# A change to a kernel

A Trainium2 kernel in raw Bass. Each change is traced through the code before it is run; then its result is given, and at the end why.

## The inputs

From the reference program:

~~~python
kernel_name = 'mk_perceiver_d1_seqx_r4_199f71'
~~~

The reference program's inputs, by name, type and shape:

~~~text
x: float32 [32, 64, 512]
ctx_2048: float32 [32, 256, 512]
mask_BxS2_bk0: bool [32, 256]
L0_attn_wq_a_w: float32 [384, 512]
L0_attn_wq_a_b: float32 [384]
L0_attn_q_norm_w: float32 [384]
L0_attn_wq_b_w: float32 [3072, 384]
L0_attn_wq_b_b: float32 [3072]
L0_attn_wkv_a_w: float32 [192, 512]
L0_attn_wkv_a_b: float32 [192]
L0_attn_kv_norm_w: float32 [128]
L0_attn_wkv_b_w: float32 [4096, 128]
L0_attn_wo_w: float32 [512, 2048]
L0_attn_wo_b: float32 [512]
L0_ffn_gate_w: float32 [512, 8]
L0_ffn_up_w: float32 [512, 2048]
L0_ffn_down_w: float32 [2048, 512]
L0_ffn_expert_weight: float32 [512, 512]
L0_ffn_ln_gamma: float32 [512]
L0_ffn_ln_beta: float32 [512]
~~~

## The kernel

This version passes the check below. Parts that the changes do not touch are left out, as marked.

~~~python
from contextlib import ExitStack
import concourse.bass as bass
from concourse import mybir
F32 = mybir.dt.float32
F32R = mybir.dt.float32r
BF16 = mybir.dt.bfloat16
U8 = mybir.dt.uint8
U16 = mybir.dt.uint16
ALU = mybir.AluOpType
ACT = mybir.ActivationFunctionType
AX_X = mybir.AxisListType.X
P = 128
BATCH, SEQ, HID, CTX = 32, 64, 512, 256
TOK = BATCH * SEQ
PAIRS = TOK // P
KH = HID // P
HEADS, QLR, KVLR, NOPE, ROPE, VD = 16, 384, 128, 128, 64, 128
KQ = QLR // P
QKD = NOPE + ROPE
ZW = QLR + KVLR + ROPE
HP = HEADS // 2
VECTORS = HEADS + KQ
# ... lines 23 to 45 left out
        self.nc, self.stage, self.at, self.end = nc, stage, at, end
# ... lines 47 to 54 left out
RAW_A, RAW_B = 2 * HEADS * P + KQ * WQ_COLS + 6 * HID, 10 * HID
OVER_X = 10
class Memory:
    def __init__(self, nc):
        def at(name, shape, offset, dt=F32):
# ... lines 60 to 72 left out
        wq, wvo = room([P, KQ, WQ_COLS]), room([P, HEADS, HID])
# ... lines 74 to 76 left out
        self.wq_raw = self.raw[:, 2 * HEADS * P:2 * HEADS * P + KQ * WQ_COLS].rearrange("p (k n) -> p k n", k=KQ)
        self.out_raw = self.raw[:, 2 * HEADS * P + KQ * WQ_COLS:].rearrange("p (h n) -> p h n", h=HEADS)
        unit = [P, 6 * HEADS // 4 * 32]
        self.sc, self.pT_hi = at("sc", unit, base), at("pT_hi", unit, base, F32R)
        self.pT, self.pT_lo = at("pT", unit, base + room(unit)), at("pT_lo", unit, base + room(unit), F32R)
        self.oT_hi = at("oT_hi", [P, HEADS // 4, 4 * P], base + half, F32R)
        self.wq_lo = at("wq_lo", [P, KQ, WQ_COLS], base + 2 * half, F32R)
# ... lines 84 to 90 left out
        self.wq_hi = at("wq_hi", [P, KQ, WQ_COLS], ctx, F32R)
        self.wvo_hi = at("wvo_hi", [P, HEADS, HID], ctx + wq, F32R)
        a = ctx + wq + wvo
        self.after = (a, end)
# ... lines 95 to 101 left out
        quad, part, z_in = 4 * tile, KH // 2 * room([P, 4 * P]), room([P, 4, ZW + ROPE])
# ... lines 103 to 119 left out
        self.xnT = (xnT_hi, xnT_lo[:, :, 0:part // 4].rearrange("p a (k n) -> p a k n", k=KH // 2))
# ... lines 121 to 130 left out
def stage_x(nc, ctx, A, scratch, mem, banks, w):
    sb, pair = mem.rest, mem.rest.pair
    x_all = nc.alloc_sbuf_tensor_at("x_x_all", [P, PAIRS, HID], F32, offset=mem.x_tiles)
    RING = 4
# ... lines 135 to 168 left out
    b_turn0, b_turn1, b_score, b_prob, b_read = banks.turn0, banks.turn1, banks.score, banks.prob, banks.read
    b_z = [banks.z0, banks.z1]
    s = {n: ctx.enter_context(nc.semaphore("x_" + n)) for n in (
# ... lines 172 to 175 left out
        "scored maxed exped inverted validated p_turned pT "
# ... lines 177 to 183 left out
    ZH = ZW // 2
# ... lines 185 to 194 left out
    def sync(sp):
# ... lines 196 to 199 left out
        def load_ctxT(p):
            if p >= RING:
                sp.wait_ge(s["scored"], p - RING + 1)
# ... lines 203 to 307 left out
    def scalar(act):
        a = nc.scalar
        flat = "p k n -> p (k n)"
        def norm(k, p, dst, src):
            act.wait_ge(s[f"shift{k}"], p + 1)
            act.wait_ge(s[f"turned{k}"], p)
            a.activation(dst[:], src, ACT.Identity, scale=rstd[k][:], bias=shift[k][:]).then_inc(s[f"norm{k}"], 1)
        def turned0(p):
            act.wait_ge(s["turned0"], p + 1)
            act.wait_ge(s["scored"], p)
# ... lines 318 to 323 left out
        def exp(p):
            act.wait_ge(s["maxed"], p + 1)
            act.wait_ge(s["p_turned"], p)
            act.wait_ge(s["validated"], p)
            a.activation(probs[:], b_score[:, 0:CTX], ACT.Exp, bias=negmax[:], accum_out=esum[:]).then_inc(s["exped"], 1)
        def turned_probs(p):
            act.wait_ge(s["p_turned"], p + 1)
# ... lines 331 to 365 left out
    def vector(dve):
# ... lines 367 to 386 left out
        def latent_var(p):
            dve.wait_ge(s["q_rstd"], p)
            dve.wait_ge(s["squared"], 2 * (p + 1))
            for n, width in enumerate((QLR, KVLR)):
# ... lines 391 to 401 left out
        def maximum(p):
            dve.wait_ge(s["scored"], p + 1)
            dve.wait_ge(s["validated"], p)
            v.tensor_reduce(negmax[:], b_score[:, 0:CTX], AX_X, ALU.max, negate=True).then_inc(s["maxed"], 1)
        def validate(p):
            dve.wait_ge(s["exped"], p + 1)
            v.reciprocal(rinv[:], esum[:]).then_inc(s["inverted"], 1)
            dve.wait_ge(s["inverted"], p + 1)
            dve.wait_ge(s["maxed"], p + 1)
# ... lines 411 to 419 left out
        def bias(p, par):
            for n in range(2):
# ... lines 422 to 427 left out
                cols = slice(ZH * n, ZH * n + ZH)
                v.tensor_tensor(zb[:, par, cols], b_z[n][:, 0:ZH], qkv_b[:, cols], ALU.add).then_inc(s["z_biased"], 1)
# ... lines 430 to 456 left out
    def tensor(pe):
# ... lines 458 to 470 left out
        def project(p, par):
            (xnT1_hi, xnT1_lo) = xnT1[par]
            pe.wait_ge(s["xT1_lo"], p + 1)
            if isinstance(p, int) and p == 0:
                pe.wait_ge(s["w_lo"], 1)
            for n in range(2):
                pe.wait_ge(s["z_biased"], 2 * p)
                cols = slice(ZH * n, ZH * n + ZH)
                for k in range(KH):
                    mm = mm3(nc, b_z[n][:, 0:ZH], (xnT1_hi[:, k], xnT1_lo[:, k]), (w_hi[:, k, cols], w_lo[:, k, cols]),
                             k == 0, k == KH - 1)
                mm.then_inc(s["z_made"], 1)
        def score(p):
            pe.wait_ge(s["xT0"], p + 1)
            pe.wait_ge(s["exped"], p)
# ... lines 486 to 490 left out
            for k in range(KH):
                if p == 0 and k % 2 == 0:
                    pe.wait_ge(s[f"ctxT_first{k // 2}"], 16)
                for b in range(2):
                    rows = slice(SEQ * b, SEQ * b + SEQ)
                    mm = t.matmul(b_score[rows, 0:CTX], xnT0[:, k, rows], ctxT[:, p % RING, k, CTX * b:CTX * b + CTX],
                                  start=False, stop=k == KH - 1)
            mm.then_inc(s["scored"], 1)
        def read(p):
# ... lines 500 to 503 left out
            for c in range(chunks):
                for b in range(2):
                    rows = slice(SEQ * b, SEQ * b + SEQ)
                    mm = t.matmul(b_read[rows], pT[:, c, rows], ctx_in[:, p % RING, chunks * b + c],
                                  start=c == 0, stop=c == chunks - 1)
            mm.then_inc(s["read"], 1)
        def slot(p, par):
# ... lines 511 to 519 left out
            if has(p - 3):
                project(p - 3, 1 - par)
            pe.wait_ge(s["exped"], p + 1)
            pe.wait_ge(s["pT"], p)
            turn(b_prob, probs, CTX // P).then_inc(s["p_turned"], 1)
# ... lines 525 to 529 left out
        return dict(read=read, project=project, turn1=turn1)
# ... lines 531 to 538 left out
def stage_m(nc, ctx, A, scratch, mem, banks, w, x):
    NP_COLS = HEADS * NOPE
    T4 = 4
    TT = T4 * P
    GROUPS = PAIRS // T4
    HU = 4
    UNITS = HEADS // HU
    PE_COLS = HU * ROPE
    QB = SEQ // 2
    BLOCKS = 6 * HU
    PARTS = P // QB
    def sem_set(names):
        return {n: ctx.enter_context(nc.semaphore("m_" + n)) for n in names.split()}
    wq_hi, wq_lo, wvo_hi, wvo_lo = mem.wq_hi, mem.wq_lo, mem.wvo_hi, mem.wvo_lo
    q_bias, rope_bias, ident, causal = mem.q_bias, mem.rope_bias, mem.ident, mem.causal
    load, low, sb = mem.loads, mem.low, Area(nc, "m", *mem.after)
    z_in = load("z_in", [P, T4, ZW + ROPE])
    wo_b = load("wo_b", [P, HID])
    by_sin, swapped = low("by_sin", [P, TT]), low("swapped", [P, TT])
    cos, sin = low("cos", [P, 2 * P]), low("sin", [P, 2 * P])
    tops, mx, adds, es, rs = (low(n, [P, 2, 3, HU]) for n in "tops mx adds es rs".split())
    x1 = sb("x1", [P, T4, HID])
    oT_lo = sb("oT_lo", [P, HU, TT], F32R)
    kv_hi, kv_lo = sb.pair("kv", [P, T4, KVLR])
    keys_all = sb("keys", [P, 2, T4, PARTS, QB])
    qT = sb("qT", [P, HU, TT])
    qpe = sb("qpe", [P, HU // 2, TT])
    zT_hi, zT_lo = sb.pair("zT", [P, KQ, TT])
    sc, pT, pT_hi, pT_lo, oT_hi = mem.sc, mem.pT, mem.pT_hi, mem.pT_lo, mem.oT_hi
    def by_part(name):
        return scratch[name].rearrange("(g c t k) d -> g c k t d", c=PARTS, t=T4, k=QB)
    def part(c):
        return slice(QB * c, QB * c + QB)
    z_t = by_part("z")
    z_loaded = ctx.enter_context(nc.semaphore("m_z_loaded"))
    Z_LOADS = 32 * PARTS
    def load_z(sp, g):
        for c in range(PARTS):
            sp.dma_start(z_in[part(c), :, 0:ZW], z_t[g, c]).then_inc(z_loaded, 16)
            sp.dma_start(z_in[part(c), :, ZW:ZW + ROPE], z_t[g, c][:, :, QLR + KVLR:ZW]).then_inc(z_loaded, 16)
    b_q, b_s, b_w, b_r = ([banks.z0, banks.z1], [banks.turn0, banks.free], [banks.score, banks.prob], [banks.turn1, banks.read])
    b_o = b_q + b_r
    s = sem_set("x1_loaded x1_biased tables x2_stored setup consts "
                "zq_turned zq_hi zq_lo k_turned0 k_turned1 k_done kv_hi kv_lo rope_made by_sin swapped by_cos "
                "qpe_done q_made q_done scored s_turned masked maxed topped shifted exped added totalled inverted normed p_turned "
                "pT_hi pT_lo "
                "pv oT_hi oT_lo projected x2_done")
    x1_t, x2_t = by_part("x1"), by_part("x2")
    SCALE = float(QKD) ** -0.5
    def slots(eng, slot):
        for n in range(UNITS):
            slot(0, n, n)
        with eng.Fori(1, GROUPS - 1) as g:
            for n in range(UNITS):
                slot(g, n, g * UNITS + n)
        for n in range(UNITS - 1):
            slot(GROUPS - 1, n, UNITS * (GROUPS - 1) + n)
    def runs(g, n, lag=0):
        if not isinstance(g, int):
            return True
        u = UNITS * g + n - lag
        return 0 <= u < UNITS * GROUPS
    def has_next(g):
        return not isinstance(g, int) or g + 1 < GROUPS
    def of_part(oT, c):
        return oT[:].rearrange("p h (t c q) -> p c t h q", t=T4, c=PARTS)[:, c]
    def sync(sp):
        def load_tables():
            sp.dma_start(cos[:], A["rope_cos_turned"]).then_inc(s["tables"], 16)
            sp.dma_start(sin[:], A["rope_sin_turned"]).then_inc(s["tables"], 16)
            sp.dma_start(wo_b[:], bcast_rows(A["L0_attn_wo_b"])).then_inc(s["tables"], 16)
        def first_z():
            for par in range(2):
                sp.wait_ge(x["s"][f"z_stored{par}"], 32)
            load_z(sp, 0)
        def store_x2(g):
            sp.wait_ge(s["x2_done"], T4 * UNITS * (g + 1))
            for c in range(PARTS):
                sp.dma_start(x2_t[g, c], x1[part(c)]).then_inc(s["x2_stored"], 16)
        def swap(u):
            for m in range(HU // 2):
                sp.wait_ge(s["by_sin"], 2 * u + m + 1)
                sp.wait_ge(s["qpe_done"], 2 * u + m)
                for quad in range(4):
                    to, of = slice(32 * quad, 32 * quad + 32), slice(32 * (quad ^ 1), 32 * (quad ^ 1) + 32)
                    sp.dma_start(swapped[to], by_sin[of]).then_inc(s["swapped"], 16)
        def load_x1(g):
            for c in range(PARTS):
                sp.dma_start(x1[part(c)], x1_t[g, c]).then_inc(s["x1_loaded"], 16)
        def slot(g, n, u, z_read):
# ... lines 629 to 636 left out
            if n == 1 and runs(g, n, UNITS):
                store_x2(g - 1)
                sp.wait_ge(s["x2_stored"], 16 * PARTS * g)
# ... lines 640 to 644 left out
    def gpsimd(pool):
# ... lines 646 to 648 left out
        for c in range(PARTS):
            rows = causal[part(c)].rearrange("p (h k) -> p h k", k=QB)
            q.affine_select(out=rows, in_=rows, compare_op=ALU.is_ge, fill=-BIG, base=0,
                            pattern=[[0, HU], [-1, QB]], channel_multiplier=1).then_inc(s["consts"], 1)
        pool.wait_ge(s["consts"], PARTS)
        def rope_add(u, m):
            pool.wait_ge(s["by_cos"], 2 * u + m + 1)
            pool.wait_ge(s["swapped"], 64 * (2 * u + m + 1))
            q.tensor_tensor(qpe[:, m], qpe[:, m], swapped[:], ALU.add).then_inc(s["qpe_done"], 1)
        def bias_x1(g):
            pool.wait_ge(s["x1_loaded"], 16 * PARTS * (g + 1))
            for j in range(T4):
                q.tensor_tensor(x1[:, j], x1[:, j], wo_b[:], ALU.add).then_inc(s["x1_biased"], 1)
        def mask(u):
            pool.wait_ge(s["s_turned"], 2 * (u + 1))
            own = sc[:].rearrange("p (b w n) -> p b w n", b=2, w=3)[:, :, 0::2]
            q.tensor_tensor(own, own, causal[:].unsqueeze(1).unsqueeze(1).broadcast_to([P, 2, 2, HU * QB]),
                            ALU.add).then_inc(s["masked"], 1)
        def norm(u):
            pool.wait_ge(s["inverted"], u + 1)
            e = sc[:].rearrange("p (n k) -> p n k", k=QB)
            q.tensor_tensor(e, e, rs[:].rearrange("p b w h -> p (b w h)").unsqueeze(2).broadcast_to([P, BLOCKS, QB]),
                            ALU.mult).then_inc(s["normed"], 1)
        def slot(g, n, u):
            if runs(g, n, 1):
                mask(u - 1)
            rope_add(u, 0)
            if runs(g, n, 1):
                norm(u - 1)
            rope_add(u, 1)
            if n == 1:
                bias_x1(g)
        def groups():
            pool.wait_ge(s["tables"], 48)
            slots(pool, slot)
        return dict(groups=groups, rope_add=rope_add, mask=mask, norm=norm)
    def scalar(act):
        a = nc.scalar
        def latent(g, j):
            act.wait_ge(s["zq_turned"], T4 * g + j + 1)
            act.wait_ge(s["q_made"], 4 * UNITS * g)
            act.wait_ge(s["rope_made"], 2 * UNITS * g)
            a.copy(zT_hi[:, :, P * j:P * j + P],
                   b_r[j % 2][:, 0:KQ * P].rearrange("p (k n) -> p k n", k=KQ)).then_inc(s["zq_hi"], 1)
        def keys(g, half, bank):
            act.wait_ge(s[f"k_turned{half}"], g + 1)
            act.wait_ge(s["scored"], UNITS * g)
            a.copy(keys_all[:, :, 2 * half:2 * half + 2].rearrange("p x j b k -> p x (j b k)"),
                   bank[:].rearrange("p (x n) -> p x n", x=2)).then_inc(s["k_done"], 1)
        def values(g):
            act.wait_ge(z_loaded, Z_LOADS * (g + 1))
            act.wait_ge(s["pv"], UNITS * g)
            a.copy(kv_hi[:], z_in[:, :, QLR:QLR + KVLR]).then_inc(s["kv_hi"], 1)
# ... lines 702 to 708 stand in the diff
            act.wait_ge(s["pv"], u)
            a.copy(pT_hi[:], pT[:]).then_inc(s["pT_hi"], 1)
        def out(u):
            act.wait_ge(s["pv"], u + 1)
            act.wait_ge(s["projected"], T4 * u)
            for c in (2, 3, 0, 1):
                a.copy(of_part(oT_hi, c), b_o[c][:].rearrange("p (t h q) -> p t h q", t=T4, h=HU)).then_inc(s["oT_hi"], 1)
        def exp(u):
            act.wait_ge(s["shifted"], u + 1)
            a.activation(sc[:], sc[:], ACT.Exp, scale=SCALE).then_inc(s["exped"], 1)
        def slot(g, n, u, values_hi):
            head = isinstance(u, int)
            if runs(g, n, 1):
                exp(u - 1)
            for h in range(HU):
                q_part(n, u, h)
            if head and u == 0:
                for j in range(2):
                    values_hi(HEADS - w.LATE + j)
            if runs(g, n, 1):
                probs(u - 1)
            if n == 3 and has_next(g):
                for j in range(2):
                    latent(g + 1, j)
            if head and u == 1:
                for j in range(2, w.LATE):
                    values_hi(HEADS - w.LATE + j)
            if n == 3 and has_next(g):
                for j in range(2, T4):
                    latent(g + 1, j)
            if runs(g, n, 1):
                out(u - 1)
            if n == 0:
                values(g)
            if n == 3 and has_next(g):
                for half in range(2):
                    keys(g + 1, half, b_w[half])
        return dict(latent=latent, keys=keys, exp=exp,
                    groups=lambda values_hi: slots(act, lambda g, n, u: slot(g, n, u, values_hi)), q_part=q_part,
                    probs=probs, out=out)
    def vector(dve):
        v = nc.vector
        def split(lo, src, hi, done):
            v.tensor_tensor(lo, src, hi.bitcast(F32), ALU.subtract).then_inc(done, 1)
        def latent(g, j):
            dve.wait_ge(s["zq_hi"], T4 * g + j + 1)
            split(zT_lo[:, :, P * j:P * j + P], b_r[j % 2][:, 0:KQ * P].rearrange("p (k n) -> p k n", k=KQ),
                  zT_hi[:, :, P * j:P * j + P], s["zq_lo"])
        def values(g):
            dve.wait_ge(s["kv_hi"], g + 1)
            split(kv_lo[:], z_in[:, :, QLR:QLR + KVLR], kv_hi[:], s["kv_lo"])
        def rotate(n, u, m):
            def times(table, dst, done):
                v.scalar_tensor_tensor(dst.rearrange("p (b q) -> p b q", b=2),
                                       b_r[m][:].rearrange("p (b q) -> p b q", b=2),
                                       rope_bias[:, HU // 2 * n + m:HU // 2 * n + m + 1],
                                       table[:].unsqueeze(1).broadcast_to([P, 2, 2 * P]), ALU.add, ALU.mult).then_inc(s[done], 1)
            dve.wait_ge(s["rope_made"], 2 * u + m + 1)
            dve.wait_ge(s["swapped"], 64 * (2 * u + m))
            times(sin, by_sin[:], "by_sin")
            dve.wait_ge(s["scored"], u)
            times(cos, qpe[:, m], "by_cos")
        def probs(u):
            dve.wait_ge(s["pT_hi"], u + 1)
            split(pT_lo[:], pT[:], pT_hi[:], s["pT_lo"])
        def out(u, half):
            for b in range(2):
                c = 2 * half + b
                dve.wait_ge(s["oT_hi"], 4 * u + 2 * (1 - half) + b + 1)
# ... lines 778 to 787 stand in the diff
            v.transpose(pT[:], sc[:]).then_inc(s["p_turned"], 1)
        def over_keys(u, own, both, op, done, behind):
            v.tensor_reduce(both[:].rearrange("p b w h -> p (b w h)"), sc[:].rearrange("p (n k) -> p n k", k=QB), AX_X, op).then_inc(s[done], 1)
            dve.wait_ge(s[done], u + 1)
            v.tensor_copy(own[:, :, 0], both[:, :, 0]).then_inc(s[behind], 1)
            v.tensor_tensor(own[:, :, 1:3], both[:, :, 1].unsqueeze(2).broadcast_to([P, 2, 2, HU]),
                            both[:, :, 2].unsqueeze(2).broadcast_to([P, 2, 2, HU]), op).then_inc(s[behind], 1)
        def shift(u):
            dve.wait_ge(s["masked"], u + 1)
            over_keys(u, mx, tops, ALU.max, "maxed", "topped")
            dve.wait_ge(s["topped"], 2 * (u + 1))
            rows = sc[:].rearrange("p (n k) -> p n k", k=QB)
            v.tensor_tensor(rows, rows, mx[:].rearrange("p b w h -> p (b w h)").unsqueeze(2).broadcast_to([P, BLOCKS, QB]),
                            ALU.subtract).then_inc(s["shifted"], 1)
        def invert(u):
            dve.wait_ge(s["exped"], u + 1)
            dve.wait_ge(s["normed"], u)
            over_keys(u, es, adds, ALU.add, "added", "totalled")
            dve.wait_ge(s["totalled"], 2 * (u + 1))
            v.reciprocal(rs[:], es[:]).then_inc(s["inverted"], 1)
        def residual(g, u, i):
            dve.wait_ge(s["projected"], T4 * u + i + 1)
            dve.wait_ge(s["x1_biased"], T4 * g + i + 1)
            if not (isinstance(u, int) and u == 0):
                dve.wait_ge(s["x2_done"], T4 * u + i - (T4 - 1))
            v.tensor_tensor(x1[:, i], b_w[i % 2][:], x1[:, i], ALU.add).then_inc(s["x2_done"], 1)
        def slot(g, n, u, values_lo, first_var):
            head = isinstance(u, int)
            def add(i):
                if runs(g, n, 2):
                    residual(g if n >= 2 else g - 1, u - 2, i)
            if runs(g, n, 1):
                shift(u - 1)
            rotate(n, u, 1)
            if runs(g, n, 1):
# ... lines 823 to 845 left out
            if head and u >= UNITS * GROUPS - 3:
                first_var(2 * (u - UNITS * GROUPS + 3) + 1)
            if runs(g, n, 1):
                out(u - 1, 1)
            turn_scores(u)
            if runs(g, n, 1):
                out(u - 1, 0)
            if n == 0:
                values(g)
            rotate((n + 1) % UNITS, u + 1, 0)
        def groups(values_lo, first_var):
            rotate(0, 0, 0)
            slots(dve, lambda g, n, u: slot(g, n, u, values_lo, first_var))
        def tables():
            dve.wait_ge(s["tables"], 48)
            dve.wait_ge(s["consts"], PARTS)
        return dict(latent=latent, groups=groups, rotate=rotate, invert=invert, probs=probs, out=out,
                    turn_scores=turn_scores, turn_probs=turn_probs, shift=shift, residual=residual, tables=tables)
    def tensor(pe):
        t_ = nc.tensor
        def turn(dst, src, n):
            for k in range(n):
                last = t_.transpose(dst[:, P * k:P * k + P], src(k), ident[:])
            return last
        def turn_latent(g, j):
            pe.wait_ge(z_loaded, Z_LOADS * (g + 1))
            if j < 2:
                pe.wait_ge(s["by_cos"], 2 * UNITS * g)
            else:
                pe.wait_ge(s["zq_lo"], T4 * g + j - 1)
            turn(b_r[j % 2], lambda k: z_in[:, j, P * k:P * k + P], KQ).then_inc(s["zq_turned"], 1)
        def turn_keys(g, half, bank):
            if not (isinstance(g, int) and g == 0):
                pe.wait_ge(s["x2_done"], T4 * (UNITS * g - 2))
            for k in range(2):
                last = turn(bank[:, 2 * P * k:2 * P * (k + 1)],
                            lambda j: z_in[:, 2 * half + j, P * (KQ + k):P * (KQ + k + 1)], 2)
            last.then_inc(s[f"k_turned{half}"], 1)
        def rope_half(g, n, u, m):
            if n == 0:
                pe.wait_ge(s["zq_lo"], T4 * (g + 1))
            if not (isinstance(u, int) and u < 2):
                pe.wait_ge(s["oT_lo"], 4 * (u - 2) + m + 1)
            elif u == 1:
                pe.wait_ge(s["by_cos"], m + 1)
            first = NP_COLS + PE_COLS * n + P * m
            cols = slice(first, first + P)
            for k in range(KQ):
                mm = mm3(nc, b_r[m][:], (wq_hi[:, k, cols], wq_lo[:, k, cols]), (zT_hi[:, k], zT_lo[:, k]), k == 0, k == KQ - 1)
            mm.then_inc(s["rope_made"], 1)
        def q_unit(g, n, u):
            for h in range(HU):
                if h < 2:
                    if isinstance(u, int) and u == 0:
                        pe.wait_ge(s["k_done"], h + 1)
                    if not (isinstance(u, int) and u < 2):
                        pe.wait_ge(s["oT_lo"], 4 * (u - 2) + 2 + h + 1)
                    elif u == 1:
                        pe.wait_ge(s["q_done"], 2 + h + 1)
                else:
                    pe.wait_ge(s["q_done"], 4 * u + h - 1)
                cols = slice(NOPE * (HU * n + h), NOPE * (HU * n + h) + NOPE)
                for k in range(KQ):
                    mm = mm3(nc, b_q[h % 2][:], (wq_hi[:, k, cols], wq_lo[:, k, cols]), (zT_hi[:, k], zT_lo[:, k]),
                             k == 0, k == KQ - 1)
                mm.then_inc(s["q_made"], 1)
        def project(n, u, i):
            pe.wait_ge(s["oT_lo"], 4 * u + 4)
            pe.wait_ge(s["x2_done"], T4 * u + i - 1 if not isinstance(u, int) or T4 * u + i else 0)
            tok = slice(P * i, P * i + P)
            for h in range(HU):
                head = HU * n + 2 * (h % 2) + h // 2
                mm = mm3(nc, b_w[i % 2][:], (oT_hi[:, h, tok], oT_lo[:, h, tok]), (wvo_hi[:, head], wvo_lo[:, head]),
                         h == 0, h == HU - 1)
            mm.then_inc(s["projected"], 1)
        def weigh(g, u, last=False):
            pe.wait_ge(s["kv_lo"], g + 1)
            if not last:
                pe.wait_ge(s["q_done"], 4 * (u + 2))
                pe.wait_ge(s["by_cos"], 2 * (u + 2))
            pe.wait_ge(s["pT_lo"], u + 1)
            for b in range(2):
                for n, (kv, p) in enumerate(((kv_hi, pT_lo), (kv_lo, pT_hi), (kv_hi, pT_hi))):
                    for k in range(2):
                        cols = slice(2 * P * b + P * k, 2 * P * b + 2 * P)
                        of = slice(3 * P * b + 2 * P * k, 3 * P * b + 2 * P + P * k)
                        for c in range(PARTS):
                            mm = t_.matmul(b_o[c][:, cols], kv[part(c), 2 * b + k], p[part(c), of],
                                           start=n == 0 and k == 0, stop=n == 2 and k == 1)
            mm.then_inc(s["pv"], 1)
        def scores(g, u):
            pe.wait_ge(s["q_done"], 4 * (u + 1))
# ... lines 938 to 962 stand in the diff
            def project_tile(i):
                if runs(g, n, 2):
                    project(before(2)[1], u - 2, i)
            head = isinstance(u, int)
            q_unit(g, n, u)
            if n == 0 and runs(g, n, 2):
                pe.wait_ge(s["k_done"], 2 * (g + 1))
            if head and u == 0:
                for j in range(2):
                    fill_values(HEADS - w.LATE + j)
            if head and u == 2:
                pe.wait_ge(w.s["lo"], w.FILLS)
            project_tile(0)
            if n == 3 and has_next(g):
                turn_latent(g + 1, 0)
            project_tile(1)
            if n == 3 and has_next(g):
                turn_latent(g + 1, 1)
            if head and u == 1:
                for j in range(2, w.LATE):
                    fill_values(HEADS - w.LATE + j)
            project_tile(2)
            if n == 3 and has_next(g):
                turn_latent(g + 1, 2)
                turn_latent(g + 1, 3)
            project_tile(3)
            if runs(g, n, 1):
                if n == 3 and has_next(g):
                    pe.wait_ge(s["zq_lo"], T4 * (g + 2))
                weigh(before(1)[0], u - 1)
            scores(g, u)
            if n == 3 and has_next(g):
                for half in range(2):
# ... lines 996 to 1006 stand in the diff
    R = 4
    KEY_FILLS = HEADS // R * KQ
    FILLS = KEY_FILLS + HEADS
    ROPE_ROUNDS = 2
    QUERY_LOADS = 6
    RAW_LOADS = QUERY_LOADS
    LATE = 5
    def __init__(self, nc, ctx, A, mem, banks):
        self.nc, self.A, self.mem, self.banks = nc, A, mem, banks
        self.vec_rows, self.vec_cols = mem.vec_rows, mem.vec_cols
        self.b_col, self.q_norm = self.vec_cols[:, 0:HEADS], self.vec_cols[:, HEADS:]
        self.s = {n: ctx.enter_context(nc.semaphore("w_" + n)) for n in
                  "vec_loaded keys_loaded raw_loaded last_loaded turned cols filled hi lo biased q_bias rope".split()}
    def bank(self, f):
        late = f - (self.FILLS - self.LATE)
        if late >= 0:
            return (self.banks.score, self.banks.prob)[late % 2]
        return self.banks.ring[f % self.R]
    def key_cols(self, f):
        first = f // self.KQ_FILLS * self.R * NOPE
        return slice(first, first + self.R * NOPE)
    def rope_cols(self, n):
        width = HEADS * ROPE // self.ROPE_ROUNDS
        return slice(HEADS * NOPE + width * n, HEADS * NOPE + width * n + width)
    KQ_FILLS = KQ
    def load_vectors(self, sp):
        sp.dma_start(self.vec_rows[:], self.A["vectors"]).then_inc(self.s["vec_loaded"], 16)
    def load_raw(self, sp, first, n, done):
        sp.dma_start(self.mem.raw[:, first:first + n], self.A["attn_raw"][:, first:first + n]).then_inc(self.s[done], 16)
    def load_keys(self, sp):
        self.load_raw(sp, 0, HEADS * P, "keys_loaded")
    def load_queries(self, sp, c):
        n = KQ * WQ_COLS // self.QUERY_LOADS
        self.load_raw(sp, 2 * HEADS * P + n * c, n, "raw_loaded")
    def load_values(self, sp):
        self.load_raw(sp, HEADS * P, HEADS * P, "last_loaded")
        out = 2 * HEADS * P + KQ * WQ_COLS
# ... lines 1044 to 1050 left out
    def fill_bias(self, pe, first, behind):
        pe.wait_ge(self.s["keys_loaded"], 16)
        pe.wait_ge(self.s["cols"], 2)
        for j in range(first, behind):
            mm = self.nc.tensor.matmul(self.banks.free[:, j:j + 1], self.mem.keys_raw[:, j], self.b_col[:, j:j + 1],
                                       start=True, stop=True)
        if behind == HEADS:
            mm.then_inc(self.s["biased"], 1)
    def columns(self, dve):
        dve.wait_ge(self.s["turned"], 1)
        self.nc.vector.tensor_copy(self.mem.rope_bias[:], self.banks.free[:, VECTORS:VECTORS + HP]).then_inc(self.s["cols"], 1)
        self.nc.vector.tensor_copy(self.vec_cols[:], self.banks.free[:, 0:VECTORS]).then_inc(self.s["cols"], 1)
    def tensor(self, pe):
        t, s, mem = self.nc.tensor, self.s, self.mem
        def fill_keys(f):
# ... lines 1066 to 1072 left out
            k, first = f % KQ, f // KQ * self.R
            for j in range(self.R):
                mm = t.matmul(self.bank(f)[:, NOPE * j:NOPE * j + NOPE],
                              mem.wq_raw[:, k, NOPE * (first + j):NOPE * (first + j) + NOPE],
                              mem.keys_raw[:, first + j], start=True, stop=True)
            mm.then_inc(s["filled"], 1)
# ... lines 1079 to 1085 left out
    def scalar(self, act):
        a, s, mem = self.nc.scalar, self.s, self.mem
        def keys_hi(f):
            act.wait_ge(s["cols"], 2)
            act.wait_ge(s["filled"], f + 1)
            a.activation(mem.wq_hi[:, f % KQ, self.key_cols(f)], self.bank(f)[:], ACT.Copy,
                         scale=self.q_norm[:, f % KQ:f % KQ + 1]).then_inc(s["hi"], 1)
# ... lines 1093 to 1096 left out
    def vector(self, dve):
        v, s, mem = self.nc.vector, self.s, self.mem
        def keys_lo(f):
            dve.wait_ge(s["hi"], f + 1)
            k, cols = f % KQ, self.key_cols(f)
            v.scalar_tensor_tensor(mem.wq_lo[:, k, cols], self.bank(f)[:], self.q_norm[:, k:k + 1], mem.wq_hi[:, k, cols].bitcast(F32),
# ... lines 1103 to 1111 left out
    def gpsimd(self, pool):
        g, s, mem = self.nc.gpsimd, self.s, self.mem
        def rope_scaled(n):
            pool.wait_ge(s["raw_loaded"], 16 * self.RAW_LOADS)
            pool.wait_ge(s["cols"], 2)
            raw = mem.wq_raw[:, :, self.rope_cols(n)]
            g.tensor_tensor(raw, raw, self.q_norm.unsqueeze(2).broadcast_to([P, KQ, HEADS * ROPE // self.ROPE_ROUNDS]),
# ... lines 1119 to 1127 left out
def stage_f(nc, ctx, A, scratch, out, mem, banks, m):
    T4 = 4
    TT = T4 * P
    GROUPS = PAIRS // T4
    LAST = GROUPS - 1
    HALF = HID // 2
# ... lines 1134 to 1173 left out
    AT = {name: c for c, name in enumerate(ORDER)}
# ... lines 1175 to 1255 left out
    def scalar(act):
# ... lines 1257 to 1281 left out
        def weigh(g, j):
# ... lines 1283 to 1287 left out
        def chunk(g, c):
            relu(g, c)
            h_round(g, c)
            if c in EXPERT:
                weigh(g, EXPERT[c])
# ... lines 1293 to 1302 left out
    def vector(dve):
# ... lines 1304 to 1321 left out
        def turned(g, j):
            dve.wait_ge(s["xT_hi"], T4 * g + j + 1)
            tok = slice(P * j, P * j + P)
# ... lines 1325 to 1387 left out
    def tensor(pe):
# ... lines 1389 to 1398 left out
        def up(g, c):
# ... lines 1400 to 1406 left out
            cols = slice(P * c, P * c + P)
            for n in range(KH):
                mm = mm3(nc, bank_u(k)[:], (up_hi[:, n, cols], up_lo[:, n, cols]),
                         (xnT_hi[:, n], xnT_lo[:, n // 2, n % 2]), n == 0, n == KH - 1)
            mm.then_inc(s["up"], 1)
        def expert(g, j):
# ... lines 1413 to 1416 left out
            cols = slice(P * j, P * j + P)
            for k in range(KH):
                mm3(nc, b_e[:, 0:NEXP + HALF], (xnT_hi[:, k, cols], xnT_lo[:, k // 2, k % 2, cols]),
                    (ex_hi[:, k, 0:NEXP + HALF], ex_lo[:, k, 0:NEXP + HALF]), k == 0, k == KH - 1)
            for k in range(KH):
                mm = mm3(nc, b_g[:, 0:HALF], (xnT_hi[:, k, cols], xnT_lo[:, k // 2, k % 2, cols]),
                         (ex_hi[:, k, NEXP + HALF:], ex_lo[:, k, NEXP + HALF:]), k == 0, k == KH - 1)
            mm.then_inc(s["expert"], 1)
        def down(g, c, j):
            slot = (KI * g + c) % 6
            cols = slice(P * j, P * j + P)
            return mm3(nc, b_d[j][:], (hT_hi[slot][:, cols], hT_lo[slot][:, cols]), (down_hi[:, c], down_lo[:, c]),
                       c == 0, c == KI - 1)
        def down_step(g, c):
# ... lines 1431 to 1435 left out
            for j in range(T4):
                if g and c == 0:
                    pe.wait_ge(s["summed"], T4 * (g - 1) + j + 1)
                mm = down(g, c, j)
            mm.then_inc(s["down"], 1)
# ... lines 1441 to 1446 left out
        def tail(g):
            if g == 0:
                pe.wait_ge(s["w_lo"], AT["down3"] + 1)
            for j in range(T4):
                if g < LAST:
                    turn(g + 1, j)
                for c in range(KI - LAG, KI):
                    if j == 0:
                        pe.wait_ge(s["h_lo"], KI * g + c + 1)
                    mm = down(g, c, j)
                mm.then_inc(s["down"], 1)
# ... lines 1458 to 1464 left out
def program(nc, A, scratch, out):
    with ExitStack() as ctx:
# ... lines 1467 to 1472 left out
        G, U = PAIRS // 4 - 1, HEADS * PAIRS // 16 - 1
        block = ctx.enter_context(nc.Block())
        @block.sync
        def _(sp):
# ... lines 1477 to 1489 left out
            sp.wait_ge(M["s"]["q_made"], 4 * (U + 1))
# ... lines 1491 to 1530 left out
        def _(act):
# ... lines 1532 to 1565 left out
            for half in range(2):
                m["keys"](0, half, M["b_q"][half])
# ... lines 1568 to 1600 left out
        def _(dve):
# ... lines 1602 to 1624 left out
                w["keys_lo"](f)
            x["latent_kv"](L, L % 2)
            for f in range(10, weights.KEY_FILLS):
                w["keys_lo"](f)
            for j in range(8):
                w["values_lo"](j)
            m["latent"](0, 0)
            m["latent"](0, 1)
            w["values_lo"](8)
            m["latent"](0, 2)
            m["latent"](0, 3)
            for j in range(9, HEADS - weights.LATE):
                w["values_lo"](j)
            m["tables"]()
            dve.wait_ge(weights.s["q_bias"], 1)
            f = F["vector"](dve)
            m["groups"](w["values_lo"], lambda j: f["first_var"](0, j))
            m["shift"](U - 1)
            dve.wait_ge(M["s"]["x1_biased"], PAIRS)
            f["norm0"](0, 0)
            m["invert"](U - 1)
            m["rotate"](3, U, 1)
            m["turn_probs"](U - 1)
            f["turned"](0, 0)
            f["norm0"](0, 1)
            m["residual"](G, U - 2, 0)
            f["turned"](0, 1)
            f["norm0"](0, 2)
            m["residual"](G, U - 2, 1)
            m["probs"](U - 1)
            f["turned"](0, 2)
            f["norm0"](0, 3)
            m["residual"](G, U - 2, 2)
            f["turned"](0, 3)
            m["residual"](G, U - 2, 3)
            f["split_weights"](0)
            m["out"](U - 1, 1)
            m["turn_scores"](U)
            m["out"](U - 1, 0)
            f["split_weights"](1)
            m["residual"](G, U - 1, 0)
            m["shift"](U)
            m["residual"](G, U - 1, 1)
            m["invert"](U)
            m["residual"](G, U - 1, 2)
            f["split_weights"](2)
            m["turn_probs"](U)
            f["split_weights"](3)
            f["square"](0, 0)
            m["residual"](G, U - 1, 3)
            m["probs"](U)
            f["square"](0, 1)
            m["out"](U, 1)
            m["out"](U, 0)
            f["square"](0, 2)
            m["residual"](G, U, 0)
            f["split_weights"](4)
            for i in range(1, 4):
                m["residual"](G, U, i)
            for c in range(3, 16):
                f["chunk"](0, c)
                if 4 <= c < 12:
                    f["split_weights"](c + 1)
            f["tail"](0)
            f["groups"]()
        @block.tensor
        def _(pe):
            x, w, m = X["tensor"](pe), weights.tensor(pe), M["tensor"](pe)
            x["turn1"](L - 1)
            x["project"](L - 2, L % 2)
            x["read"](L)
            w["fill_keys"](0)
            w["fill_keys"](1)
            x["project"](L - 1, 1 - L % 2)
            w["fill_keys"](2)
            x["turn1"](L)
            w["fill_keys"](3)
            x["project"](L, L % 2)
            w["fill_keys"](4)
            w["fill_keys"](5)
            for f in range(6, weights.KEY_FILLS):
                w["fill_keys"](f)
            for j in range(8):
                w["fill_values"](j)
            m["turn_latent"](0, 0)
            m["turn_latent"](0, 1)
            pe.wait_ge(X["s"]["z_biased"], 2 * PAIRS)
            for half in range(2):
                m["turn_keys"](0, half, M["b_q"][half])
            w["fill_values"](8)
            m["turn_latent"](0, 2)
            m["turn_latent"](0, 3)
            for j in range(9, HEADS - weights.LATE):
                w["fill_values"](j)
            pe.wait_ge(weights.s["rope"], weights.ROPE_ROUNDS + 2)
            m["rope_half"](0, 0, 0, 0)
            m["rope_half"](0, 0, 0, 1)
            pe.wait_ge(weights.s["rope"], 3 * weights.ROPE_ROUNDS)
            pe.wait_ge(weights.s["lo"], weights.FILLS - weights.LATE)
            m["groups"](w["fill_values"])
            f = F["tensor"](pe)
            m["q_unit"](G, 3, U)
            pe.wait_ge(M["s"]["s_turned"], 2 * U)
            f["turn"](0, 0)
            m["project"](1, U - 2, 0)
            f["turn"](0, 1)
            m["project"](1, U - 2, 1)
            pe.wait_ge(M["s"]["by_cos"], 2 * (U + 1))
            f["turn"](0, 2)
            m["project"](1, U - 2, 2)
            f["turn"](0, 3)
            m["project"](1, U - 2, 3)
# ... lines 1737 to 1743 stand in the diff
            m["project"](2, U - 1, 3)
            pe.wait_ge(F["s"]["relu"], 2)
            m["weigh"](G, U, last=True)
            f["up"](0, 2)
            for i in range(4):
                m["project"](3, U, i)
            for c in range(3, 16):
                f["chunk"](0, c)
            f["tail"](0)
            f["groups"]()
_INS = ["x", "mask_BxS2_bk0", "L0_attn_wo_b", "L0_ffn_gate_w", "L0_ffn_up_w", "L0_ffn_down_w", "L0_ffn_expert_weight", "L0_ffn_ln_gamma",
        "L0_ffn_ln_beta"]
def rope_tables():
    import numpy as np
    inv = (1.0 / np.float32(10000.0) ** (np.arange(0, ROPE, 2, dtype=np.float32) / np.float32(ROPE))).astype(np.float32)
    f = np.arange(SEQ, dtype=np.float32)[:, None] * inv[None, :]
    cos, sin = np.cos(f).astype(np.float32), np.sin(f).astype(np.float32)
    return np.concatenate([cos, cos], 1), np.concatenate([-sin, sin], 1)
def rope_tables_turned():
    import numpy as np
    cos, sin = rope_tables()
    return (np.tile(np.concatenate([t, t], 1).T.reshape(P, 2, 1, SEQ // 2), (1, 1, 4, 1)).reshape(P, 2 * P) for t in (cos, -sin))
def picks():
    import numpy as np
    one = 0x3F80
    rows = np.zeros((BATCH, TOK), np.uint16)
    rows[np.arange(TOK) // SEQ, np.arange(TOK)] = one
    return rows
def laid_out(inputs):
    import numpy as np
    ctx = np.asarray(inputs["ctx_2048"])
    q_b = np.asarray(inputs["L0_attn_wq_b_w"]).reshape(HEADS, QKD, QLR)
    kv_b = np.asarray(inputs["L0_attn_wkv_b_w"]).reshape(HEADS, 2, NOPE, KVLR)
    wo = np.asarray(inputs["L0_attn_wo_w"])
    q_bias = np.asarray(inputs["L0_attn_wq_b_b"]).reshape(HEADS, QKD)
    rows = np.concatenate([inputs["L0_attn_wq_a_b"], inputs["L0_attn_wkv_a_b"], inputs["L0_attn_kv_norm_w"]])
    return {
        "small": np.concatenate([np.concatenate([np.concatenate(rope_tables(), 1)] * 2, 0), np.tile(rows, (P, 1))], 1),
        "vectors": np.concatenate([q_bias[:, 0:NOPE], np.asarray(inputs["L0_attn_q_norm_w"]).reshape(KQ, P),
# ... lines 1783 to 1786 left out
        "attn_raw": np.concatenate([
            kv_b.transpose(2, 1, 0, 3).reshape(P, 2 * HEADS * KVLR),
            np.concatenate([q_b[:, 0:NOPE].transpose(1, 2, 0).reshape(NOPE, KQ, P, HEADS).transpose(0, 1, 3, 2).reshape(P, KQ, HEADS * P),
                            q_b[:, NOPE:].reshape(HEADS * ROPE, KQ, P).transpose(2, 1, 0)], 2).reshape(P, KQ * WQ_COLS),
            wo.reshape(HID, HEADS, VD).transpose(2, 1, 0).reshape(P, HEADS * HID)], 1),
    }
def kernel(**inputs):
# ... lines 1794 to 1803 left out
    out = nc.dram_tensor("out_dram", (BATCH, SEQ, HID), F32, kind="ExternalOutput").ap()
# ... lines 1805 to 1809 left out
~~~

## The check

Each version is built for the chip and then run in the instruction-level simulator with its race detector on. The run must end, and the outputs must be finite and agree with the reference within bounds. A version can fail by a data race, a semaphore race, a deadlock, NaN or inf, wrong values, a read of memory that it has not written, or a refusal by the build. The simulator fills memory that was never written with NaN and refuses most reads of bytes that still belong to an earlier tile.

## Change 1, to the kernel above

~~~diff
--- before.py
+++ after.py
@@ -702,7 +702,7 @@
         def q_part(n, u, h):
             act.wait_ge(s["q_made"], 4 * u + h + 1)
             act.wait_ge(s["scored"], u)
-            a.activation(qT[:, h], b_q[h % 2][:], ACT.Identity,
+            a.activation(qT[:, 2 * (h % 2) + h // 2], b_q[h % 2][:], ACT.Identity,
                          bias=q_bias[:, HU * n + h:HU * n + h + 1]).then_inc(s["q_done"], 1)
         def probs(u):
             act.wait_ge(s["p_turned"], u + 1)
@@ -778,10 +778,8 @@
                 split(of_part(oT_lo, c), b_o[c][:].rearrange("p (t h q) -> p t h q", t=T4, h=HU), of_part(oT_hi, c), s["oT_lo"])
         def turn_scores(u):
             dve.wait_ge(s["scored"], u + 1)
-            to = sc[:].rearrange("p (w n) -> p w n", w=6)
-            for h in range(2):
-                v.transpose(to[:, :, P // 2 * h:P // 2 * h + P // 2],
-                            b_s[h][:, 0:3 * P].rearrange("p (w n) -> p w n", w=6)).then_inc(s["s_turned"], 1)
+            for b in range(2):
+                v.transpose(sc[:, 3 * P * b:3 * P * b + 3 * P], b_s[b][:, 0:3 * P]).then_inc(s["s_turned"], 1)
         def turn_probs(u):
             dve.wait_ge(s["normed"], u + 1)
             dve.wait_ge(s["pv"], u)
@@ -938,25 +936,24 @@
             pe.wait_ge(s["qpe_done"], 2 * (u + 1))
             pe.wait_ge(s["k_done"], 2 * (g + 1))
             pe.wait_ge(s["s_turned"], 2 * u)
-            W = HU // 2 * QB
-            def cols(b, k):
-                return slice(3 * W * b + 2 * W * k, 3 * W * b + 2 * W + W * k)
-            def queries(q, b, k, c):
-                return q.rearrange("p m (t c q) -> p c t m q", t=T4, c=PARTS)[:, c, 2 * b + k:2 * b + 2]
             for b in range(2):
                 for k in range(2):
-                    for h in range(2):
-                        for c in range(PARTS):
-                            t_.matmul(b_s[h][part(c), cols(b, k)], keys_all[:, 0, 2 * b + k, c], queries(qT[:, h::2], b, k, c),
-                                      start=b == 0 and k == 0, stop=False)
-            for b in range(2):
-                for k in range(2):
-                    for h in range(2):
-                        for c in range(PARTS):
-                            of = slice(SEQ * h, SEQ * h + SEQ)
-                            mm = t_.matmul(b_s[h][part(c), cols(b, k)], keys_all[of, 1, 2 * b + k, c], queries(qpe[of], b, k, c),
-                                           start=False, stop=b == 1 and k == 1)
-            mm.then_inc(s["scored"], 1)
+                    for c in range(PARTS):
+                        t_.matmul(b_s[b][part(c), 2 * P * k:2 * P + P * k], keys_all[:, 0, 2 * b + k, c], queries(qT[:], b, k, c),
+                                  start=k == 0, stop=False)
+            rope_scores((0, 1))
+        def queries(q, b, k, c):
+            return q.rearrange("p m (t c q) -> p c t m q", t=T4, c=PARTS)[:, c, 2 * b + k:2 * b + 2]
+        def rope_scores(heads):
+            for k in range(2):
+                for c in range(PARTS):
+                    for b, h in enumerate(heads):
+                        of = slice(SEQ * h, SEQ * h + SEQ)
+                        to = b_s[b][part(c), 0:3 * P].rearrange("p (w h n) -> p h w n", w=3, h=2)[:, h, 2 * k:2 + k]
+                        mm = t_.matmul(to, keys_all[of, 1, 2 * b + k, c], queries(qpe[of], b, k, c), start=False, stop=heads[0] == 1 and k == 1)
+            return mm
+        def scores_end():
+            rope_scores((1, 0)).then_inc(s["scored"], 1)
         def slot(g, n, u, fill_values):
             def before(lag):
                 return (g, n - lag) if n >= lag else (g - 1, n - lag + UNITS)
@@ -996,11 +993,12 @@
                     turn_keys(g + 1, half, b_w[half])
             ahead = (g, n + 1) if n < 3 else (g + 1, 0)
             rope_half(*ahead, u + 1, 0)
+            scores_end()
             rope_half(*ahead, u + 1, 1)
         def groups(fill_values):
             slots(pe, lambda g, n, u: slot(g, n, u, fill_values))
         return dict(turn_latent=turn_latent, turn_keys=turn_keys, rope_half=rope_half, groups=groups, q_unit=q_unit,
-                    project=project, weigh=weigh, scores=scores)
+                    project=project, weigh=weigh, scores=scores, scores_end=scores_end)
     return dict(sync=sync, gpsimd=gpsimd, scalar=scalar, vector=vector, tensor=tensor, s=s, b_q=b_q,
                 ALL=UNITS * GROUPS, X2_STORES=16 * PARTS)
 class Weights:
@@ -1737,7 +1735,9 @@
             pe.wait_ge(F["s"]["xT_lo"], 4)
             m["weigh"](G, U - 1)
             m["scores"](G, U)
-            for i in range(3):
+            m["project"](2, U - 1, 0)
+            m["scores_end"]()
+            for i in range(1, 3):
                 m["project"](2, U - 1, i)
             f["up"](0, 0)
             f["up"](0, 1)
~~~

### Trace

1. Hunks in order.
 - `q_part`: head h of a unit goes to qT slot `2 * (h % 2) + h // 2`, so heads 0,1,2,3 go to slots 0,2,1,3. Semaphores are unchanged.
 - `turn_scores`: two 2-D transposes `b_s[b][:, 0:3 * P]` to `sc[:, 3P*b : 3P*b+3P]` replace two strided ones; `s_turned` still rises by 2 a unit.
 - `scores`: banks b_s[0], b_s[1] are now split by b instead of head parity; the rope part is cut into `rope_scores((0, 1))` inside `scores` and `rope_scores((1, 0))` in `scores_end`, which alone increments `scored`.
 - `slot` on the PE: `scores_end()` sits between the two `rope_half(*ahead, u + 1, ...)` calls.
 - The returned dict gains `scores_end`.
 - Tail of the PE program: `project(2, U - 1, 0)`, then `scores_end()`, then `project` for i = 1, 2.

2. Sizes. PAIRS = 2048 / 128 = 16, GROUPS = 4, UNITS = 4, G = 3, U = 16*16/16 - 1 = 15. `slots` covers u = 0 to 14; unit 15 is written out in the tail.

3. Does qT slot order agree with the sc layout? Old bank h held `qT[:, h::2]`, that is heads h and h+2, placed at sc columns 64h of each 128-wide window. A window was therefore heads 0,2,1,3. The new qT slots hold heads 0,2,1,3 and `queries(qT[:], b, k, c)` gives [t, 4, 32], 128 columns per window. For k=0 the output is 0:256 against two t tiles; for k=1 it is 256:384 against one. The counts agree, and sc windows are unchanged in meaning, so mask, norm, `weigh` and `project`'s `2 * (h % 2) + h // 2` keep their order.

4. Rope target: `0:3 * P` viewed as (w=3, h=2, n=64), then `[:, h, 2 * k:2 + k]`, gives [32, 2, 64] for k=0 and [32, 1, 64] for k=1. The moving operand is `queries(qpe[of], ...)` with 2 or 1 tiles of 2 heads by 32. Counts are 128 and 64 on both sides, and 64h lands on heads h, h+2. The 384 fp32 columns take 1536 bytes, inside one 2 KiB bank.

5. Accumulation: `start=k == 0` clears the bank for quadrant c once per b, and k=1 with start False writes columns 256:384 whose bits are clear, so it overwrites. Both rope halves then add onto set bits. `rope_half` writes b_r, that is banks.turn1 and banks.read, so none of its clears falls on b_s = turn0, free between the halves.

6. Could different row tiles meet in one bank? The Trainium skill, on PSUM, says two TensorE writes from different row tiles of one tiling mode to one bank × quadrant collide. `rope_scores((0, 1))` sends row tile 0 to b_s[0] and row tile 64 to b_s[1]; `scores_end` swaps them. Between the two stand nine full 128-row matmuls of `rope_half` in a slot, or the twelve of `project` in the tail. Full-row matmuls occupy both row tiles, so the halves are kept apart.

7. Hazards from the later `scored`. Writers of qpe (`dve.wait_ge(s["scored"], u)` before `times(cos, ...)`), of qT (`act.wait_ge(s["scored"], u)`) and of keys (`UNITS * g`) all wait for the count that now comes after both rope halves. The b_s reader `turn_scores` waits `scored` u+1, and the next unit's `scores` waits `s_turned` 2(u+1). No reader gets ahead.

8. Can the slot block itself, since `rope_half(..., u + 1, 0)` now precedes `scored`? For u = 0 it waits `by_cos` 1, from `rotate(0, 0, 0)`, which precedes the DVE slots. For u = 5 it waits `oT_lo` 4*4 + 1 = 17. On the DVE, slot 5 runs `out(4, 1)` before `turn_scores(5)`, and `out(4, 1)` raises `oT_lo` from 16 to 18. ACT's `out(4)` needs `pv` 5, posted by `weigh` before `scores`, and `projected` 16. For u = 3, 7, 11, `zq_lo` was already awaited before `weigh`. For u = 14, the need is 4*13 + 1 = 53, met by `out(13, 1)`. The slots run.

9. The tail uses `project`, not `rope_half`, as separator. What does it wait for? `project(2, U - 1, 0)` opens with `pe.wait_ge(s["oT_lo"], 4 * u + 4)`, with u = 14: 60. Each `out` call raises `oT_lo` by 2 (one split per b), so units 0 to 13 give 56, `out(14, 1)` gives 58, and only `out(14, 0)` gives 60.

10. Where does the DVE issue `out(14, 0)`? The tail reads:
 `m["out"](U - 1, 1)`
 `m["turn_scores"](U)`
 `m["out"](U - 1, 0)`
 `turn_scores(15)` opens with `dve.wait_ge(s["scored"], 16)`. Slots 0 to 14 post 15 increments; the sixteenth comes from the tail's `m["scores_end"]()`, which stands after `project(2, U - 1, 0)` on the PE.

11. The cycle: the PE waits for `oT_lo` 60 before `scores_end`; the DVE waits for `scored` 16 before the split that would make 60. Both are waits in their engine's own in-order stream, so neither is passed over. Could another instruction post either count? `scored` has one increment, in `scores_end`; `oT_lo` has one, in `out`. Before the change, `scores(G, U)` itself posted 16 before any `project(2, U - 1, ...)`, so that order was open. The difference from step 8 is that `rope_half` m=0 needs only the first increment of the preceding unit, while `project` needs all four.

12. Does anything fail earlier? New names `queries`, `rope_scores` and `scores_end` are closures of `tensor` defined before any call; `scores_end` is in the dict. The transposes take one PSUM input and write fp32 SBUF in whole 32×32 blocks. Steps 3 to 8 found nothing in units 0 to 14.

13. Weighing: layouts, banks and semaphores of the steady loop hold. The tail has a certain circular wait between PE and DVE at unit 15, on every schedule. The forecast is that the run stops there with the two engines waiting on each other.

Verdict before the run: it deadlocks (chance of passing: 3 in 100).

### Result

The version failed with a data race.

~~~text
PsumBankConflict: PSUM bank conflict (core 0): PE WRITE(b_turn0) and the earlier PE WRITE(b_turn0) both use PSUM bank 0, partitions 0-31, and nothing orders them: the earlier instruction is PE instruction #929 and engine PE is only synchronized with PE instructions through #902. PSUM collision: two Tensor Engine matmuls from different row tiles (stationary operands at SBUF partitions 0 and 64, tiling mode 64x32) write the same PSUM bank quadrant (partitions 0-31 and 0-31) without ordering. The PE array runs different row tiles of one tiling mode concurrently; on trn2 this is NRT error 1004 (PSUM_COLLISION) at 4 or more fp32 columns per matmul and silently wrong sums at 1-2 columns.
Prior Instruction I-6666 :  PE Matmult out=[dt.float32@b_turn0_set+256:[[512, 32], [1, 64]]] in=[dt.float32@m_qpe_166_set+128:[[1024, 64], [512, 2], [1, 32]], dt.float32@m_keys_164_set+640:[[1024, 64], [1, 32]]] start_tensor_calc=False stop_tensor_calc=False tile_size=(64, 32) tile_position=(0, 0) 
Current Instruction I-6684 :  PE Matmult out=[dt.float32@b_turn0_set+64:[[512, 32], [128, 2], [1, 64]]] in=[dt.float32@m_qpe_166_set+65536:[[1024, 64], [128, 2], [512, 2], [1, 32]], dt.float32@m_keys_164_set+66048:[[1024, 64], [1, 32]]] start_tensor_calc=False stop_tensor_calc=False tile_size=(64, 32) tile_position=(64, 0) 
~~~

## Trying a fix

PE #929 is the k=1, c=0 matmul of `rope_scores((0, 1))`: row tile 0, b_turn0 columns 256-319, quadrant 0. The current matmul opens `rope_scores((1, 0))` from row tile 64, at column 64 of that quadrant. PE is synchronized only through #902. Change 1 swaps parities per bank and leaves only `rope_half` between. Step 6 wrongly takes those nine full-row matmuls for ordering. A completion count on the first half, awaited by `scores_end`, supplies it; it also serves the tail, where no `rope_half` runs. The tail has a second fault, the cycle of steps 9-11: `project(2, U - 1, 0)` awaits `oT_lo` 60, while `turn_scores(U)`, ahead of `out(U - 1, 0)`, awaits `scored` 16. `scores_end` therefore moves ahead of that `project`.

~~~diff
--- before.py
+++ after.py
@@ -583,5 +583,5 @@
                 "qpe_done q_made q_done scored s_turned masked maxed topped shifted exped added totalled inverted normed p_turned "
                 "pT_hi pT_lo "
-                "pv oT_hi oT_lo projected x2_done")
+                "pv oT_hi oT_lo projected x2_done rope_scored")
     x1_t, x2_t = by_part("x1"), by_part("x2")
     SCALE = float(QKD) ** -0.5
@@ -942,5 +942,5 @@
                         t_.matmul(b_s[b][part(c), 2 * P * k:2 * P + P * k], keys_all[:, 0, 2 * b + k, c], queries(qT[:], b, k, c),
                                   start=k == 0, stop=False)
-            rope_scores((0, 1))
+            rope_scores((0, 1)).then_inc(s["rope_scored"], 1)
         def queries(q, b, k, c):
             return q.rearrange("p m (t c q) -> p c t m q", t=T4, c=PARTS)[:, c, 2 * b + k:2 * b + 2]
@@ -953,5 +953,6 @@
                         mm = t_.matmul(to, keys_all[of, 1, 2 * b + k, c], queries(qpe[of], b, k, c), start=False, stop=heads[0] == 1 and k == 1)
             return mm
-        def scores_end():
+        def scores_end(u):
+            pe.wait_ge(s["rope_scored"], u + 1)
             rope_scores((1, 0)).then_inc(s["scored"], 1)
         def slot(g, n, u, fill_values):
@@ -994,5 +995,5 @@
             ahead = (g, n + 1) if n < 3 else (g + 1, 0)
             rope_half(*ahead, u + 1, 0)
-            scores_end()
+            scores_end(u)
             rope_half(*ahead, u + 1, 1)
         def groups(fill_values):
@@ -1736,6 +1737,6 @@
             m["weigh"](G, U - 1)
             m["scores"](G, U)
+            m["scores_end"](U)
             m["project"](2, U - 1, 0)
-            m["scores_end"]()
             for i in range(1, 3):
                 m["project"](2, U - 1, i)
~~~

Unit u posts `rope_scored` u + 1 on the last matmul of its first half, and PE waits for it before the row tiles swap. Increment and wait follow one another in PE's own stream, so no cycle arises. In the tail, `scored` 16 now precedes the wait for `oT_lo` 60. The risks are one more semaphore out of a total partly left out, and a fault hidden in the new layout, which recounts correctly; a pass is likely. Chance of passing: 88 in 100.

The patched version passed the check.

The pass shows no conflict and no stall with the new wait and the moved call both in; neither ran alone, nor on a chip. The wait cures the race by proving the first half complete. "Leaves only `rope_half` between" is false: `turn_keys` also stands there where n is 3, and `project` stood there in the tail. The patch gives up that `project` as the tail's separator, so PE waits straight after the first half.

## Why change 1 failed

The rule is on the Trainium skill's PSUM page: different row tiles may not write one bank at once, and software must synchronize them. Before the change, `b_s[h]` took rope matmuls from one head parity only. The second rule: a wait may not precede, in its engine's stream, the increment on which its own count depends; `scores(G, U)` used to post `scored` itself.

Harm on a chip is not shown: the collision is real there, but the full-row matmuls between may already keep these halves apart.

The trace in hindsight. Step 6 found the exact pair and closed it wrongly: "Full-row matmuls occupy both row tiles, so the halves are kept apart." The test was whether any wait between the halves of a slot proves the first half complete. `oT_lo`, `by_cos` and `zq_lo` in `rope_half` do not, nor does `x2_done` in `turn_keys`, and `scored` is incremented only after the second half. Step 6's counts of nine and twelve also assume three matmuls per `mm3`, whose body is not printed, and leave out the eight transposes of `turn_keys` where `n` is 3.

Step 12's "found nothing in units 0 to 14" falls with it. So does step 13's "layouts, banks and semaphores of the steady loop hold", as to the banks, and with it the forecast that the run gets as far as the tail. Every unit carries the pair, while the deadlock waits at unit 15.

Steps 9 to 11 recount correctly. That cycle follows from the code, though no run reached it: the race stopped the first, and the patched version lacks the cycle, having moved `m["scores_end"](U)` ahead of `m["project"](2, U - 1, 0)`.

To carry over. When a change lets matmuls from different row tiles of one tiling mode write one PSUM bank quadrant, look for a wait that proves the first tile's matmuls complete before the second tile's start. Matmuls placed between them on the same queue are not such a wait.
